# A change to a kernel

A Trainium2 kernel in raw Bass. Each change is traced through the code before it is run; then its result is given, and at the end why.

## The inputs

From the reference program:

~~~python
kernel_name = 'mk_decoder_postln_d1_seqx_r4_6a3bc6'
~~~

The reference program's inputs, by name, type and shape:

~~~text
x: float32 [64, 128, 256]
ctx_1024: float32 [64, 128, 256]
L0_attn_Wq: float32 [256, 256]
L0_attn_Wk: float32 [256, 256]
L0_attn_Wv: float32 [256, 256]
L0_attn_Wf: float32 [256, 256]
L0_attn_bf: float32 [256]
L0_attn_Wg: float32 [256, 256]
L0_attn_Wout: float32 [256, 256]
L0_attn_gamma: float32 [256]
L0_attn_beta: float32 [256]
L0_xattn_Wq: float32 [256, 256]
L0_xattn_bq: float32 [256]
L0_xattn_Wk: float32 [256, 256]
L0_xattn_bk: float32 [256]
L0_xattn_Wv: float32 [256, 256]
L0_xattn_bv: float32 [256]
L0_xattn_Wo: float32 [256, 256]
L0_xattn_bo: float32 [256]
L0_ffn_w_gate: float32 [768, 256]
L0_ffn_w_up: float32 [768, 256]
L0_ffn_w_down: float32 [256, 768]
~~~

## The kernel

This version passes the check below. Parts that the changes do not touch are left out, as marked.

~~~python
from contextlib import ExitStack
import concourse.bass as bass
from concourse import mybir
ALU = mybir.AluOpType
ACT = mybir.ActivationFunctionType
AX = mybir.AxisListType
F32 = mybir.dt.float32
# ... lines 8 to 13 stand in the diff
H, HD = 16, 16
KC = D // P
HALF = 2
HH = H // HALF
FF = 768
FC = FF // P
QBLOCK = 32
EPS = 1e-5
MAGIC = 12582912.0
MAGIC16 = 192.0
QMAX = 32767.0
TINY = 1e-12
SIG_TOP = 65535.0 / 65536.0
class Chain:
    def __init__(self, eng, sem, start=0):
        self.eng, self.sem, self.start, self.n = eng, sem, start, 0
    def did(self, ins):
        ins.then_inc(self.sem, 1)
        self.n += 1
    def wait(self):
        self.eng.wait_ge(self.sem, self.start + self.n)
    def wait_apart(self, seen):
        self.wait()
        self.eng.sem_inc(seen, 1)
# ... lines 38 to 40 left out
def setup_block(nc, t, w):
    with ExitStack() as ctx:
        def sb(name, shape, dt=F32):
            return ctx.enter_context(nc.sbuf_tensor(name, shape, dt))
        def sem(name):
            return ctx.enter_context(nc.semaphore(name))
# ... lines 47 to 61 left out
        loaded = sem("setup_loaded")
# ... lines 63 to 65 left out
        turned = sem("setup_turned")
        taken = sem("setup_taken")
        row_made = sem("setup_row_made")
        NT = 16 // 4 + 2 * FC * KC // 4 + KC * FC // 4
        with nc.Block() as block:
# ... lines 71 to 91 left out
            def _(pool):
                nc.gpsimd.memset(t["ident"][:], 0.0).then_inc(ident_set, 1)
                pool.wait_ge(ident_set, 1)
                nc.gpsimd.affine_select(out=t["ident"][:], in_=t["ident"][:], compare_op=ALU.not_equal, fill=1.0,
                                        base=0, pattern=[[-1, P]], channel_multiplier=1).then_inc(ident_set, 1)
            @block.vector
            def _(dve):
# ... lines 99 to 118 left out
                for raw_, s_, r_, ci, nch in ((rawf, su, ru, cu, 2 * FC), (rawd, sd, rd, cd, KC)):
                    flat = raw_.rearrange("p a c d -> p (a c d)") if raw_ is rawf else raw_.rearrange("p c d -> p (c d)")
                    blocks = flat.rearrange("p (n q) -> p n q", q=QBLOCK)
                    nb = blocks.shape[1]
# ... lines 123 to 127 left out
                    top = t["top_u"] if raw_ is rawf else cdm
# ... lines 129 to 146 left out
                for i in range(4):
                    src = bank()
                    V.tensor_copy(t["w_x"][:, i].rearrange("p k o -> p (k o)"), src[:]).then_inc(taken, 1)
                for hi, lo in ([(t["w_uh"], t["w_ul"])] * (2 * FC * KC // 4) + [(t["w_dh"], t["w_dl"])] * (KC * FC // 4)):
                    src = bank()
# ... lines 152 to 161 left out
                V.tensor_copy(t["top_d"][:], tps[1][:, 0:D]).then_inc(taken, 1)
            @block.tensor
            def _(pe):
                T = nc.tensor
# ... lines 166 to 190 left out
def recurrence_block(nc, t, x_d, o_d):
    T = 8
# ... lines 193 to 198 left out
    IJ = HD * HD
    KEPT = HH - 1
    with ExitStack() as ctx:
        def sb(name, shape, dt=F32):
            return ctx.enter_context(nc.sbuf_tensor(name, shape, dt))
        def sem(name):
            return ctx.enter_context(nc.semaphore(name))
# ... lines 206 to 209 left out
        last = sb("rec_last", [P, IJ * (T + 1)])
# ... lines 211 to 226 left out
        stored = [sem(f"stored{i}") for i in range(2)]
        zeroed = sem("rec_zeroed")
        CR = 2
# ... lines 230 to 244 left out
        with nc.Block() as block:
            @block.sync
            def _(sp):
                for u in range(2):
                    sp.sem_inc(stored[u], 32)
                def load(pair, slot):
                    for k in range(2):
                        sp.dma_start(xin[k * B:(k + 1) * B, slot, :], x_d[:, bass.ds(pair * 2 + k, 1), :]
                                     .rearrange("b a d -> b (a d)")).then_inc(x_loaded[slot], 16)
# ... lines 254 to 402 left out
def attention_block(nc, t, x_d, ctx_d, o_d):
    NP = B // 2
    CR = 2
    NV, NG = 4, 2
    with ExitStack() as ctx:
        def sb(name, shape, dt=F32):
            return ctx.enter_context(nc.sbuf_tensor(name, shape, dt))
        def sem(name):
            return ctx.enter_context(nc.semaphore(name))
        def bank(name):
            return ctx.enter_context(nc.psum_tensor(name, [P, 512], F32))
# ... lines 414 to 466 left out
        with nc.Block() as block:
            @block.sync
            def _(sp):
                def load(pair, slot):
                    rows = bass.ds(2 * pair, 2)
                    for dst, src in ((xs, x_d), (cs, ctx_d), (os_, o_d)):
                        sp.dma_start(dst[:, slot], src[rows].rearrange("b t d -> t b d")).then_inc(a_loaded[slot], 16)
# ... lines 474 to 480 left out
            def _(pe):
                T = nc.tensor
# ... lines 483 to 511 left out
                def shift(n):
                    pe.wait_ge(q["m_ready"], n + 1)
                    wait_if(pe, q["mt_ready"], n)
                    T.transpose(F2H, t["mparts"].rearrange("p a h -> p (a h)"), t["ident_b"][:]).then_inc(q["mt_made"], 1)
# ... lines 516 to 601 left out
            def _(act):
                A = nc.scalar
# ... lines 604 to 617 left out
                def step(p, s, before, front, attn):
# ... lines 619 to 624 left out
                    if attn:
                        act.wait_ge(q["q_flat"], 2 * p)
                        for kc in range(KC):
                            for v in range(NV + NG, HH):
                                A.activation(qm[:, 1 - s, kc, :, v], qT[:, kc].rearrange("p (b n) -> p b n", b=2), ACT.Copy,
                                             scale=t["own"][:, v:v + 1]).then_inc(q["q_maska"], 1)
                    if front:
# ... lines 632 to 635 left out
                        for kc in range(KC):
                            A.activation(ogb[:, kc], F0[:, kc * 2 * P:(kc + 1) * 2 * P], ACT.Identity,
                                         bias=t["beta"][:, kc:kc + 1], scale=t["gamma"][:, kc:kc + 1]).then_inc(q["ogb_ready"], 1)
                    if attn:
                        shift_out(n0)
                    if front:
                        act.wait_ge(q["k_made"], p + 1)
                        for kc in range(KC):
                            A.activation(kT[:, s, kc], F1[:, kc * 2 * P:(kc + 1) * 2 * P], ACT.Identity,
                                         bias=t["bk"][:, kc:kc + 1]).then_inc(q["k_ready"], 1)
# ... lines 646 to 655 left out
                    if front:
# ... lines 657 to 659 left out
                        for kc in range(KC):
                            A.activation(qT[:, kc], F1[:, kc * 2 * P:(kc + 1) * 2 * P], ACT.Identity,
                                         bias=t["bq"][:, kc:kc + 1], scale=1.0 / HD ** 0.5).then_inc(q["q_flat"], 1)
                steps(act, step)
            @block.vector
            def _(dve):
# ... lines 666 to 668 left out
                KF, KA = 5, 6
                def maxima(n, c):
                    for g in range(4):
                        dve.wait_ge(q["s_made"], 4 * n + g + 1)
                        V.tensor_reduce(mneg[:, 4 * g:4 * g + 4], SB[g % 2].rearrange("p (h k) -> p h k", h=4),
                                        AX.X, ALU.max, negate=True).then_inc(q["s_taken"], 1)
                    dve.wait_ge(q["s_taken"], CR + 4 * n + 4)
                    c.did(V.tensor_copy(t["mparts"][:, 0], mneg[:]))
                    c.wait()
                    V.tensor_tensor(t["mparts"][:, 1], mneg[:], t["mparts"][:, 0], ALU.subtract).then_inc(q["m_ready"], 1)
# ... lines 679 to 684 left out
                def residual(n, s, b):
                    dve.wait_ge(q["wo_made"], n + 1)
                    V.tensor_tensor(res2[:], BA[:, 0:D], x1b[:, s, b], ALU.add).then_inc(q["res2_ready"], 1)
                def finish(n, c):
# ... lines 689 to 695 left out
                    x2 = t["x2"][:, bass.ds(n, 1), :].rearrange("p a d -> p (a d)")
# ... lines 697 to 715 left out
                def step(p, s, before, front, attn):
                    n0, so = 2 * p - 2, 1 - s
                    cf = Chain(dve, q["a_front"], KF * p)
# ... lines 719 to 742 left out
                    if front:
                        dve.wait_ge(q["wout_made"], p + 1)
                        V.tensor_tensor(res1.rearrange("p b d -> p (b d)"), xs[:, s].rearrange("p b d -> p (b d)"),
                                        F1[:], ALU.add).then_inc(q["res1_ready"], 1)
# ... lines 747 to 753 left out
                    if front:
                        dve.wait_ge(q["q_flat"], 2 * p + 2)
                        for kc in range(KC):
                            for v in range(NV):
                                V.tensor_scalar(qm[:, s, kc, :, v], qT[:, kc].rearrange("p (b n) -> p b n", b=2),
                                                t["own"][:, v:v + 1], None, ALU.mult).then_inc(q["q_maskv"], 1)
# ... lines 760 to 766 left out
            def _(pool):
                G = nc.gpsimd
                def power(var, v, mv, rs, rstd):
                    pool.wait_ge(var, v)
                    G.tensor_tensor(rs, mv, t["half_pow"][:, 0:rs.shape[1]], ALU.pow).then_inc(rstd, 1)
                def step(p, s, before, front, attn):
                    n0 = 2 * p - 2
                    if has_next(p, front):
                        power(q["var_o"], p + 2, mv_o[:, :, 1], rs_o[:], q["rstd_o"])
                    if front:
                        power(q["var_1"], p + 1, mv_1[:, :, 1], rs_1[:], q["rstd_1"])
                        pool.wait_ge(q["x1_ready"], 2 * p + 2)
                        G.tensor_tensor(x1b[:, s], x1[:], t["bo"][:].unsqueeze(1).to_broadcast([P, 2, D]),
                                        ALU.add).then_inc(q["x1b_ready"], 1)
                    if attn:
                        power(q["var_2"], n0 + 1, mv_2[:, 1:2], rs_2[:], q["rstd_2"])
                    if front:
                        pool.wait_ge(q["q_flat"], 2 * p + 2)
                        pool.sem_inc(q["masks_seen"], 1)
                        for kc in range(KC):
                            for v in range(NV, NV + NG):
                                G.tensor_scalar(qm[:, s, kc, :, v], qT[:, kc].rearrange("p (b n) -> p b n", b=2),
                                                t["own"][:, v:v + 1], 0.0, ALU.mult, ALU.add).then_inc(q["q_maskg"], 1)
                    if attn:
                        power(q["var_2"], n0 + 2, mv_2[:, 1:2], rs_2[:], q["rstd_2"])
                power(q["var_o"], 1, mv_o[:, :, 1], rs_o[:], q["rstd_o"])
                steps(pool, step)
def feedforward_block(nc, t, g_d, u_d, out_d):
# ... lines 795 to 810 stand in the diff
        sc = sb("ff_scales", [P, 16])
        cf = sb("ff_coef", [P, 2 * FC])
        early = ExitStack()
        xq = early.enter_context(nc.sbuf_tensor("ff_xq", [P, NT, 2, KC, TOK], F16))
        S_X, R_X, S_U, S_G, R_U, R_G, S_2, R_2, K_2, S_UO, R_O, K_O = range(12)
        def one(i):
            return sc[:, i:i + 1]
        banks = [ctx.enter_context(nc.psum_tensor(f"ff_bank{i}", [P, 512], F32)) for i in range(6)]
        turnb = [ctx.enter_context(nc.psum_tensor(f"ff_turn{i}", [P, 1024], F16)) for i in range(2)]
        def weights(part, kc, a, c):
            return t[part][:, ((kc * 2 + a) * FC + c) * P:((kc * 2 + a) * FC + c + 1) * P]
        def chunk_products(T, bank_, a, c, tile, done):
            terms = [(wp, xp, kc) for kc in range(KC) for wp, xp in (("w_uh", 0), ("w_uh", 1), ("w_ul", 0))]
            for i, (wp, xp, kc) in enumerate(terms):
# ... lines 825 to 838 stand in the diff
                    V = nc.vector
                    v = Chain(dve, q["vchain"])
                    v.did(V.tensor_reduce(top1[:, 0:1], t["x2_top"][:], AX.X, ALU.max))
                    v.wait()
                    dve.sem_inc(q["part"], 1)
                    dve.wait_ge(q["all"], 1)
                    v.did(V.tensor_scalar(one(S_X), topa[:, 0:1], 1.0 / QMAX, TINY, ALU.mult, ALU.max))
                    v.wait()
# ... lines 847 to 879 stand in the diff
                    v.wait()
                    v.did(V.tensor_reduce(top1[:], topr.rearrange("p (a c) -> p a c", a=2), AX.X, ALU.max))
                    v.wait()
                    dve.sem_inc(q["part"], 1)
                    dve.wait_ge(q["all"], 2)
                    v.did(V.tensor_scalar(topa[:], topa[:], one(S_X), 1.0 / QMAX, ALU.mult, ALU.mult))
                    v.wait()
                    v.did(V.tensor_scalar(sc[:, S_U:S_G + 1], topa[:], TINY, None, ALU.max))
                    v.wait()
                    v.did(V.reciprocal(sc[:, R_U:R_G + 1], sc[:, S_U:S_G + 1]))
                    v.wait()
# ... lines 891 to 893 left out
                    v.wait()
                @block.gpsimd
                def _(pool):
                    pool.wait_ge(q["part"], 1)
                    nc.gpsimd.partition_all_reduce(topa[:, 0:1], top1[:, 0:1], P, RMAX).then_inc(q["all"], 1)
                    pool.wait_ge(q["part"], 2)
                    nc.gpsimd.partition_all_reduce(topa[:], top1[:], P, RMAX).then_inc(q["all"], 1)
                @block.tensor
                def _(pe):
# ... lines 903 to 909 stand in the diff
                                for b in range(BT):
                                    m = T.transpose(turnb[part][:, (kc * BT + b) * P:(kc * BT + b + 1) * P],
                                                    src[:, s, b * D + kc * P:b * D + (kc + 1) * P], t["ident_h"][:])
                            m.then_inc(q["turned"], 1)
                    def products(n):
                        pe.wait_ge(q["kept"], 2 + 2 * n + 2)
                        tile = xq[:, bass.ds(n, 1)].rearrange("p a h k n -> p (a h) k n")
                        for k in range(2 * FC):
                            pe.wait_ge(q["maxed"], n * 2 * FC + k + 1)
                            chunk_products(T, banks[k % 6], k // FC, k % FC, tile, q["made"])
                    turn(0, 0)
                    with pe.Fori(0, NT // 2 - 1) as j:
                        for u in range(2):
                            turn(2 * j + u + 1, (u + 1) % 2)
                            products(2 * j + u)
                    turn(NT - 1, 1)
                    products(NT - 2)
# ... lines 927 to 953 stand in the diff
                        with pe.Fori(0, NT) as n:
                            tile = xq[:, bass.ds(n, 1)].rearrange("p a h k n -> p (a h) k n")
                            for c in range(FC):
                                pe.wait_ge(q["rounded"], n * FC + c + 1)
                                chunk_products(nc.tensor, banks[c], a, c, tile, q["made"])
# ... lines 959 to 1060 stand in the diff
                            v.wait()
                            v.did(V.tensor_scalar(topa[:, 1:2], topa[:, 0:1], one(K_O), 1.0 / QMAX, ALU.mult, ALU.mult))
                            v.wait()
                            v.did(V.tensor_scalar(one(S_UO), topa[:, 1:2], TINY, None, ALU.max))
                            v.wait()
                            v.did(V.reciprocal(one(R_O), one(S_UO)))
# ... lines 1067 to 1094 stand in the diff
        early.close()
# ... lines 1096 to 1116 stand in the diff
                    for s in range(2):
                        sp.sem_inc(stored[s], 16)
                    def load(n, s):
                        sp.dma_start(pin[:, s], u_d[bass.ds(n, 1)].rearrange("a p n -> (a p) n")).then_inc(loaded[s], 16)
                    def store(n, s):
                        sp.wait_ge(q["outs"], BT + BT * (n + 1))
                        sp.dma_start(out_d[bass.ds(n * BT, BT)].rearrange("b t d -> t b d"), ob[:, s]).then_inc(stored[s], 16)
# ... lines 1124 to 1134 stand in the diff
                        store(n, n % 2)
                    for s in range(2):
                        sp.wait_ge(stored[s], 16 + 8 * NT)
# ... lines 1138 to 1153 stand in the diff
                    pe.sem_inc(q["made"], 4)
                    with pe.Fori(0, NT // 2) as j:
                        for u in range(2):
                            n = 2 * j + u
                            pe.wait_ge(q["low"], 4 + 2 * n + 2)
                            for b in range(BT):
                                bank_ = banks[2 * u + b // 2][:, b % 2 * D:(b % 2 + 1) * D]
                                if b % 2 == 0:
                                    pe.wait_ge(q["scaled"], 2 * n + b // 2 + 1)
                                i = 0
                                for c in range(FC):
                                    at = slice(c * TOK + b * S, c * TOK + (b + 1) * S)
                                    for xp, wp in ((hi, "w_dh"), (hi, "w_dl"), (lo, "w_dh")):
                                        m = T.matmul(bank_, xp[:, u, at], t[wp][:, c * D:(c + 1) * D],
                                                     start=(i == 0), stop=(i == 3 * FC - 1))
                                        i += 1
                                if b % 2 == 1:
                                    m.then_inc(q["made"], 1)
# ... lines 1172 to 1215 stand in the diff
                        for b in range(BT):
                            c.did(V.bn_aggr(mv[:, s, b], st[:, s, b]))
# ... lines 1218 to 1245 stand in the diff
            return ctx.enter_context(nc.sbuf_tensor(name, shape, dt))
        NT = B * S // 512
        stats_seen = ctx.enter_context(nc.semaphore("stats_seen"))
        o_d = nc.dram_tensor("rec_scratch", (B, S, D), F32).ap()
        g_d = nc.dram_tensor("gate_scratch", (NT, P, FC * 512), F32).ap()
        u_d = nc.dram_tensor("product_scratch", (NT, P, FC * 512), F32).ap()
        t = {
            "ident": sb("ident", [P, P]), "ident_b": sb("ident_b", [P, P], BF16), "ident_h": sb("ident_h", [P, P], F16),
# ... lines 1254 to 1257 left out
            "x2": sb("x2", [P, B, D]), "x2_top": sb("x2_top", [P, B]),
        }
        with ExitStack() as early:
            def se(name, shape, dt=F32):
                return early.enter_context(nc.sbuf_tensor(name, shape, dt))
# ... lines 1263 to 1299 left out
~~~

## The check

Each version is built for the chip and then run in the instruction-level simulator with its race detector on. The run must end, and the outputs must be finite and agree with the reference within bounds. A version can fail by a data race, a semaphore race, a deadlock, NaN or inf, wrong values, a read of memory that it has not written, or a refusal by the build. The simulator fills memory that was never written with NaN and refuses most reads of bytes that still belong to an earlier tile. The race detector takes semaphore waits and drains, with what follows from them, as order. Queue order serves between TensorE's matmuls and transposes, except in the row-tile case below; on another engine it does not order a compute instruction's write after an earlier compute instruction's read, whatever the distance. It also counts as data races, when nothing orders them, two engines on one PSUM bank and 32-partition quadrant, reads included; two matmuls from different row tiles of one tiling mode into one bank and quadrant; and two Pool instructions in which different Q7 cores both read or both write the same 16 partitions, the cores being counted from each operand's start partition. A wait on an engine's compute instruction covers its earlier compute instructions. Most reads of SBUF or PSUM bytes last written under another tensor's name are refused, padding included.

## Change 1, to the kernel above

~~~diff
--- before.py
+++ after.py
@@ -8,6 +8,7 @@
 F16 = mybir.dt.float16
 BF16 = mybir.dt.bfloat16
 I16 = mybir.dt.int16
+U16 = mybir.dt.uint16
 RMAX = bass.bass_isa.ReduceOp.max
 P = 128
 B, S, D = 64, 128, 256
@@ -795,16 +796,17 @@
     TOK = 512
     NT = B * S // TOK
     BT = TOK // S
-    CR = 2
-    NS = 4
     HC = FC // 2
-    U = 4
+    NG = 2 * NT
+    W = HC * TOK
+    I_MULT = 65536.0
     with ExitStack() as ctx:
         def sb(name, shape, dt=F32):
             return ctx.enter_context(nc.sbuf_tensor(name, shape, dt))
         def sem(name):
             return ctx.enter_context(nc.semaphore(name))
         top = sb("ff_top", [P, 2 * FC, NT])
+        topg = sb("ff_topg", [P, NG])
         topr = sb("ff_topr", [P, 2 * FC])
         top1 = sb("ff_top1", [P, 2])
         topa = sb("ff_topa", [P, 2])
@@ -825,14 +827,12 @@
                 m = T.matmul(bank_[:], weights(wp, kc, a, c), tile[:, xp, kc],
                              start=(i == 0), stop=(i == len(terms) - 1))
             m.then_inc(done, 1)
-        def low16(ap):
-            return ap.bitcast(I16).rearrange("p (n two) -> p n two", two=2)[:, :, 0]
         with ExitStack() as c1:
-            xr = c1.enter_context(nc.sbuf_tensor("s1_round", [P, 2, BT * D], F32))
+            xi = c1.enter_context(nc.sbuf_tensor("s1_whole", [P, 2, BT * D], I16))
             xh = c1.enter_context(nc.sbuf_tensor("s1_high", [P, 2, BT * D], F16))
             xl = c1.enter_context(nc.sbuf_tensor("s1_low", [P, 2, BT * D], F16))
             q = {n: c1.enter_context(nc.semaphore("s1_" + n)) for n in
-                 "part all vchain split turned kept made maxed".split()}
+                 "part all vchain whole high low turned kept made maxed".split()}
             with nc.Block() as block:
                 @block.vector
                 def _(dve):
@@ -847,33 +847,32 @@
                     v.did(V.reciprocal(one(R_X), one(S_X)))
                     v.wait()
                     dve.sem_inc(q["maxed"], 6)
-                    BASE = 3
-                    def split(n, s, base):
-                        w = Chain(dve, q["vchain"], base)
+                    def whole(n, s):
+                        V.tensor_scalar(xi[:, s], t["x2"][:, bass.ds(n * BT, BT), :].rearrange("p b d -> p (b d)"),
+                                        one(R_X), None, ALU.mult).then_inc(q["whole"], 1)
+                    def low(n, s):
+                        dve.wait_ge(q["high"], n + 1)
                         dve.wait_ge(q["turned"], 2 * n + 2)
-                        w.did(V.tensor_scalar(xr[:, s], t["x2"][:, bass.ds(n * BT, BT), :].rearrange("p b d -> p (b d)"),
-                                              one(R_X), MAGIC, ALU.mult, ALU.add))
-                        w.wait()
-                        w.did(V.tensor_scalar(xh[:, s], xr[:, s], MAGIC, None, ALU.subtract))
-                        w.wait()
-                        V.scalar_tensor_tensor(xl[:, s], xr[:, s], MAGIC, xh[:, s], ALU.subtract,
-                                               ALU.subtract).then_inc(q["split"], 1)
-                    def maxima(n):
+                        V.tensor_tensor(xl[:, s], xi[:, s], xh[:, s], ALU.subtract).then_inc(q["low"], 1)
+                    def maxima(n, u, ahead):
                         for k in range(2 * FC):
                             dve.wait_ge(q["made"], n * 2 * FC + k + 1)
                             V.tensor_reduce(top[:, k, bass.ds(n, 1)], banks[k % 6][:], AX.X, ALU.max,
                                             apply_absolute_value=True).then_inc(q["maxed"], 1)
-                    split(0, 0, BASE)
-                    split(1, 1, BASE + 2)
+                            if ahead and k == 1:
+                                whole(n + 2, u)
+                            if ahead and k == 5:
+                                low(n + 2, u)
+                    whole(0, 0)
+                    whole(1, 1)
+                    low(0, 0)
+                    low(1, 1)
                     with dve.Fori(0, (NT - 2) // 2) as j:
                         for u in range(2):
-                            n = 2 * j + u
-                            maxima(n)
-                            split(n + 2, u, BASE + 4 + 4 * j + 2 * u)
-                    maxima(NT - 2)
-                    maxima(NT - 1)
+                            maxima(2 * j + u, u, True)
+                    maxima(NT - 2, 0, False)
+                    maxima(NT - 1, 1, False)
                     dve.wait_ge(q["maxed"], 6 + NT * 2 * FC)
-                    v = Chain(dve, q["vchain"], BASE + 2 * NT)
                     v.did(V.tensor_reduce(topr[:], top[:], AX.X, ALU.max))
                     v.wait()
                     v.did(V.tensor_tensor(topr[:], topr[:], t["top_u"][:], ALU.mult))
@@ -903,7 +902,7 @@
                     T = nc.tensor
                     pe.sem_inc(q["turned"], 4)
                     def turn(n, s):
-                        pe.wait_ge(q["split"], n + 1)
+                        pe.wait_ge(q["low"], n + 1)
                         for part, src in ((0, xh), (1, xl)):
                             pe.wait_ge(q["kept"], 2 * n + part + 1)
                             for kc in range(KC):
@@ -927,27 +926,37 @@
                     products(NT - 1)
                 @block.scalar
                 def _(act):
+                    A = nc.scalar
                     act.sem_inc(q["kept"], 2)
-                    with act.Fori(0, NT) as n:
+                    def high(n, s):
+                        act.wait_ge(q["whole"], n + 1)
+                        act.wait_ge(q["turned"], 2 * n + 1)
+                        A.activation(xh[:, s], xi[:, s], ACT.Copy).then_inc(q["high"], 1)
+                    def keep(n):
                         for part in range(2):
                             act.wait_ge(q["turned"], 4 + 2 * n + part + 1)
-                            nc.scalar.activation(xq[:, bass.ds(n, 1), part].rearrange("p a k n -> p (a k n)"),
-                                                 turnb[part][:], ACT.Copy).then_inc(q["kept"], 1)
+                            A.activation(xq[:, bass.ds(n, 1), part].rearrange("p a k n -> p (a k n)"),
+                                         turnb[part][:], ACT.Copy).then_inc(q["kept"], 1)
+                    high(0, 0)
+                    high(1, 1)
+                    with act.Fori(0, (NT - 2) // 2) as j:
+                        for u in range(2):
+                            keep(2 * j + u)
+                            high(2 * j + u + 2, u)
+                    keep(NT - 2)
+                    keep(NT - 1)
         def middle_sweep(name, a, scratch, pre):
             with ExitStack() as c2:
                 def sb2(nm, shape, dt=F32):
                     return c2.enter_context(nc.sbuf_tensor(name + nm, shape, dt))
-                r = sb2("round", [P, NS, TOK])
-                rf = sb2("whole", [P, NS, TOK])
-                other = sb2("other", [P, NS, TOK])
-                ob = sb2("out", [P, 2, HC * TOK])
-                ib = sb2("in", [P, 2, HC * TOK]) if pre else None
+                whole = sb2("whole", [P, 2, W], I16)
+                other = sb2("other", [P, 2, W], I16 if pre else U16)
+                src = sb2("in" if pre else "sigmoid", [P, 2, W])
+                ob = sb2("out", [P, 2, W])
                 q = {n_: c2.enter_context(nc.semaphore(name + n_)) for n_ in
-                     "made seen rounded floated sigged ready backed chain outs maxed part all".split()}
+                     "made rounded sourced fixed prod maxed chain part all seen".split()}
                 loaded, stored = ([c2.enter_context(nc.semaphore(f"{name}{n_}{i}")) for i in range(2)]
                                   for n_ in ("loaded", "stored"))
-                def place(i, k):
-                    return i * U + k // FC, k % FC, k % NS
                 with nc.Block() as block:
                     @block.tensor
                     def _(pe):
@@ -959,102 +968,75 @@
                     @block.scalar
                     def _(act):
                         A = nc.scalar
-                        def sigmoid(i, k):
-                            n, c, z = place(i, k)
-                            act.wait_ge(q["rounded"], 6 + n * FC + c + 1)
-                            act.wait_ge(q["outs"], n * FC + c + 1)
-                            A.activation(other[:, z], low16(r[:, z]), ACT.Sigmoid,
-                                         scale=one(S_G)).then_inc(q["sigged"], 1)
-                        def floats(i, k):
-                            n, c, z = place(i, k)
-                            act.wait_ge(q["rounded"], 6 + n * FC + c + 1)
-                            act.wait_ge(q["outs"], n * FC + c + 1)
-                            A.activation(rf[:, z], r[:, z], ACT.Copy, bias=-MAGIC).then_inc(q["floated"], 1)
-                        def back(i, k):
-                            n, c, z = place(i, k)
-                            act.wait_ge(q["ready"], n * FC + c + 1)
-                            A.activation(other[:, z], other[:, z], ACT.Copy,
-                                         bias=-(MAGIC if pre else MAGIC16)).then_inc(q["backed"], 1)
-                        first = floats if pre else sigmoid
-                        with act.Fori(0, NT // U) as i:
-                            first(i, 0)
-                            for k in range(U * FC):
-                                if k + 1 < U * FC:
-                                    first(i, k + 1)
-                                back(i, k)
+                        act.sem_inc(q["rounded"], FC)
+                        act.sem_inc(q["prod"], 2)
+                        act.sem_inc(q["fixed"], 2)
+                        def rounds(n, s):
+                            act.wait_ge(q["prod"], 2 * n + s + 1)
+                            for k in range(HC):
+                                c = s * HC + k
+                                act.wait_ge(q["made"], n * FC + c + 1)
+                                A.activation(whole[:, s, k * TOK:(k + 1) * TOK], banks[c][:], ACT.Copy,
+                                             scale=cf[:, a * FC + c:a * FC + c + 1]).then_inc(q["rounded"], 1)
+                        def sigmoid(n, s):
+                            act.wait_ge(q["rounded"], FC + n * FC + (s + 1) * HC)
+                            act.wait_ge(q["fixed"], 2 * n + s + 1)
+                            A.activation(src[:, s], whole[:, s], ACT.Sigmoid, scale=one(S_G)).then_inc(q["sourced"], 1)
+                        with act.Fori(0, NT) as n:
+                            rounds(n, 0)
+                            rounds(n, 1)
+                            if not pre:
+                                sigmoid(n, 0)
+                                sigmoid(n, 1)
                     @block.gpsimd
                     def _(pool):
                         G = nc.gpsimd
-                        def floats(i, k):
-                            n, c, z = place(i, k)
-                            pool.wait_ge(q["rounded"], 6 + n * FC + c + 1)
-                            pool.wait_ge(q["outs"], n * FC + c + 1)
-                            pool.sem_inc(q["seen"], 1)
-                            G.tensor_scalar(rf[:, z], r[:, z], 1.0, -MAGIC, ALU.mult,
-                                            ALU.add).then_inc(q["floated"], 1)
-                        with pool.Fori(0, NT // U) as i:
-                            if not pre:
-                                floats(i, 0)
-                            for k in range(U * FC):
-                                n, c, z = place(i, k)
-                                if not pre and k + 1 < U * FC:
-                                    floats(i, k + 1)
-                                if c % HC == 0:
-                                    pool.wait_ge(stored[c // HC], 16 * (n + 1))
-                                    pool.wait_ge(q["maxed"], n * FC + c + HC)
-                                pool.wait_ge(q["floated"], n * FC + c + 1)
-                                pool.wait_ge(q["backed"], n * FC + c + 1)
-                                G.tensor_tensor(ob[:, c // HC, c % HC * TOK:(c % HC + 1) * TOK], other[:, z],
-                                                rf[:, z], ALU.mult).then_inc(q["outs"], 1)
+                        with pool.Fori(0, NT) as n:
+                            for s in range(2):
+                                if pre:
+                                    pool.wait_ge(loaded[s], 16 * (n + 1))
+                                else:
+                                    pool.wait_ge(q["sourced"], 2 * n + s + 1)
+                                pool.wait_ge(q["prod"], 2 * n + s + 1)
+                                pool.sem_inc(q["seen"], 1)
+                                G.tensor_scalar(other[:, s], src[:, s], one(K_2) if pre else I_MULT, 0.0,
+                                                ALU.mult, ALU.add).then_inc(q["fixed"], 1)
                         pool.wait_ge(q["part"], 1)
                         nc.gpsimd.partition_all_reduce(topa[:, 0:1], top1[:, 0:1], P, RMAX).then_inc(q["all"], 1)
                     @block.vector
                     def _(dve):
                         V = nc.vector
-                        dve.sem_inc(q["rounded"], 6)
-                        dve.sem_inc(q["outs"], NS)
-                        dve.sem_inc(q["maxed"], FC)
-                        def rounded(i, k):
-                            n, c, z = place(i, k)
-                            dve.wait_ge(q["made"], n * FC + c + 1)
-                            dve.wait_ge(q["outs"], n * FC + c + 1)
-                            V.tensor_scalar(r[:, z], banks[c][:], cf[:, a * FC + c:a * FC + c + 1], MAGIC,
-                                            ALU.mult, ALU.add).then_inc(q["rounded"], 1)
-                        def factor(i, k):
-                            n, c, z = place(i, k)
+                        def product(n, s):
+                            dve.wait_ge(q["fixed"], 2 + 2 * n + s + 1)
                             if pre:
-                                if c % HC == 0:
-                                    dve.wait_ge(loaded[c // HC], 16 * (n + 1))
-                                V.tensor_scalar(other[:, z], ib[:, c // HC, c % HC * TOK:(c % HC + 1) * TOK],
-                                                one(K_2), MAGIC, ALU.mult, ALU.add).then_inc(q["ready"], 1)
-                            else:
-                                dve.wait_ge(q["sigged"], n * FC + c + 1)
-                                V.tensor_scalar(other[:, z], other[:, z], SIG_TOP, MAGIC16,
-                                                ALU.min, ALU.add).then_inc(q["ready"], 1)
-                        def largest(i, k):
-                            n, c, z = place(i, k)
-                            dve.wait_ge(q["outs"], NS + n * FC + c + 1)
-                            V.tensor_reduce(top[:, c, bass.ds(n, 1)], ob[:, c // HC, c % HC * TOK:(c % HC + 1) * TOK],
+                                dve.wait_ge(q["rounded"], FC + n * FC + (s + 1) * HC)
+                            dve.wait_ge(q["maxed"], 2 * n + s + 1)
+                            dve.wait_ge(stored[s], 16 * (n + 1))
+                            V.tensor_tensor(ob[:, s], whole[:, s], other[:, s], ALU.mult).then_inc(q["prod"], 1)
+                        def largest(n, s):
+                            dve.wait_ge(q["prod"], 2 + 2 * n + s + 1)
+                            V.tensor_reduce(topg[:, bass.ds(2 * n + s, 1)], ob[:, s],
                                             AX.X, ALU.max, apply_absolute_value=True).then_inc(q["maxed"], 1)
-                        with dve.Fori(0, NT // U) as i:
-                            for k in range(U * FC + 4):
-                                for stage, late in ((rounded, 0), (factor, 2), (largest, 4)):
-                                    if 0 <= k - late < U * FC:
-                                        stage(i, k - late)
-                        dve.wait_ge(q["maxed"], FC + NT * FC)
+                        dve.sem_inc(q["maxed"], 2)
+                        with dve.Fori(0, NT) as n:
+                            product(n, 0)
+                            product(n, 1)
+                            largest(n, 0)
+                            largest(n, 1)
+                        dve.wait_ge(q["maxed"], 2 + NG)
                         v = Chain(dve, q["chain"])
-                        v.did(V.tensor_reduce(top1[:, 0:1], top[:, 0:FC].rearrange("p c n -> p (c n)"), AX.X, ALU.max))
+                        v.did(V.tensor_reduce(top1[:, 0:1], topg[:], AX.X, ALU.max))
                         v.wait()
                         dve.sem_inc(q["part"], 1)
                         dve.wait_ge(q["all"], 1)
                         if not pre:
-                            v.did(V.tensor_scalar(topa[:, 1:2], topa[:, 0:1], one(S_G), 1.0 / QMAX, ALU.mult, ALU.mult))
+                            v.did(V.tensor_scalar(topa[:, 1:2], topa[:, 0:1], one(S_G), 1.0 / (I_MULT * QMAX), ALU.mult, ALU.mult))
                             v.wait()
                             v.did(V.tensor_scalar(one(S_2), topa[:, 1:2], TINY, None, ALU.max))
                             v.wait()
                             v.did(V.reciprocal(one(R_2), one(S_2)))
                             v.wait()
-                            v.did(V.tensor_scalar(one(K_2), one(R_2), one(S_G), None, ALU.mult))
+                            v.did(V.tensor_scalar(one(K_2), one(R_2), one(S_G), 1.0 / I_MULT, ALU.mult, ALU.mult))
                             v.wait()
                         else:
                             v.did(V.tensor_scalar(one(K_O), one(S_U), one(S_2), None, ALU.mult))
@@ -1067,28 +1049,32 @@
                             v.wait()
                             v.did(V.tensor_scalar(one(K_O), one(K_O), one(R_O), None, ALU.mult))
                             v.wait()
+                            v.did(V.tensor_scalar(t["top_d"][:], t["top_d"][:], one(S_UO), None, ALU.mult))
+                            v.wait()
                     @block.sync
                     def _(sp):
                         for s in range(2):
                             sp.sem_inc(stored[s], 16)
                         def part(d, n, s):
-                            return d[bass.ds(n, 1), :, s * HC * TOK:(s + 1) * HC * TOK].rearrange("a p n -> (a p) n")
+                            return d[bass.ds(n, 1), :, s * W:(s + 1) * W].rearrange("a p n -> (a p) n")
                         def load(n, s):
-                            sp.dma_start(ib[:, s], part(scratch[0], n, s)).then_inc(loaded[s], 16)
+                            sp.dma_start(src[:, s], part(scratch[0], n, s)).then_inc(loaded[s], 16)
                         def store(n, s):
-                            sp.wait_ge(q["outs"], NS + FC * n + HC * (s + 1))
+                            sp.wait_ge(q["prod"], 2 + 2 * n + s + 1)
                             sp.dma_start(part(scratch[1], n, s), ob[:, s]).then_inc(stored[s], 16)
                         if pre:
                             load(0, 0)
                             load(0, 1)
                         with sp.Fori(0, NT - 1) as n:
                             for s in range(2):
+                                if pre:
+                                    sp.wait_ge(q["fixed"], 2 + 2 * n + s + 1)
+                                    load(n + 1, s)
                                 store(n, s)
-                                if pre:
-                                    load(n + 1, s)
                         store(NT - 1, 0)
                         store(NT - 1, 1)
                         for s in range(2):
+                            sp.wait_ge(q["maxed"], 2 + NG)
                             sp.wait_ge(stored[s], 16 + 16 * NT)
         middle_sweep("s2_", 1, (None, g_d), False)
         middle_sweep("s3_", 0, (g_d, u_d), True)
@@ -1096,21 +1082,22 @@
         with ExitStack() as c4:
             def sb4(nm, shape, dt=F32):
                 return c4.enter_context(nc.sbuf_tensor("s4_" + nm, shape, dt))
-            W = FC * TOK
-            pin = sb4("in", [P, 2, W])
-            whole = sb4("whole", [P, 2, W])
-            halves = (slice(0, W // 2), slice(W // 2, W))
-            hi = sb4("high", [P, 2, W], F16)
-            lo = sb4("low", [P, 2, W], F16)
+            WT = FC * TOK
+            pin = sb4("in", [P, 2, WT])
+            whole = sb4("whole", [P, 2, WT], I16)
+            hi = sb4("high", [P, 2, WT], F16)
+            lo = sb4("low", [P, 2, WT], F16)
             y = sb4("y", [P, 2, BT * D])
             st = sb4("st", [P, 2, BT, 6])
             mv = sb4("mv", [P, 2, BT, 2])
             rs = sb4("rs", [P, 2, BT])
+            nb = sb4("nb", [P, 2, BT])
             ob = sb4("out", [P, 2, BT, D])
             q = {n_: c4.enter_context(nc.semaphore("s4_" + n_)) for n_ in
-                 "rounded high floated low made scaled var rstd outs chain".split()}
+                 "whole high low made scaled added var rstd shift outs chain".split()}
             loaded, stored = ([c4.enter_context(nc.semaphore(f"s4_{n_}{i}")) for i in range(2)]
                               for n_ in ("loaded", "stored"))
+            halves = (slice(0, WT // 2), slice(WT // 2, WT))
             with nc.Block() as block:
                 @block.sync
                 def _(sp):
@@ -1124,11 +1111,11 @@
                     load(0, 0)
                     load(1, 1)
                     for n in (0, 1):
-                        sp.wait_ge(q["floated"], n + 1)
+                        sp.wait_ge(q["whole"], n + 1)
                         load(n + 2, n)
                     with sp.Fori(0, NT // 2 - 2) as j:
                         for u in range(2):
-                            sp.wait_ge(q["floated"], 2 * j + u + 3)
+                            sp.wait_ge(q["whole"], 2 * j + u + 3)
                             load(2 * j + u + 4, u)
                             store(2 * j + u, u)
                     for n in range(NT - 4, NT):
@@ -1138,16 +1125,26 @@
                 @block.scalar
                 def _(act):
                     A = nc.scalar
-                    with act.Fori(0, NT // 2) as j:
+                    act.sem_inc(q["outs"], BT)
+                    def high(n, u):
+                        act.wait_ge(q["whole"], n + 1)
+                        act.wait_ge(q["made"], 2 * n + 2)
+                        for h in halves:
+                            A.activation(hi[:, u, h], whole[:, u, h], ACT.Copy).then_inc(q["high"], 1)
+                    def normed(n, s, before):
+                        act.wait_ge(stored[s], 16 * (before + 1))
+                        act.wait_ge(q["shift"], n + 1)
+                        for b in range(BT):
+                            A.activation(ob[:, s, b], y[:, s, b * D:(b + 1) * D], ACT.Identity, bias=nb[:, s, b:b + 1],
+                                         scale=rs[:, s, b:b + 1]).then_inc(q["outs"], 1)
+                    high(0, 0)
+                    high(1, 1)
+                    with act.Fori(0, NT // 2 - 1) as j:
                         for u in range(2):
-                            n = 2 * j + u
-                            act.wait_ge(q["rounded"], n + 1)
-                            act.wait_ge(q["low"], 2 * n + 2)
-                            A.activation(whole[:, u], pin[:, u], ACT.Copy, bias=-MAGIC).then_inc(q["floated"], 1)
-                            act.wait_ge(q["floated"], n + 1)
-                            act.wait_ge(q["made"], 2 * n + 2)
-                            for h in halves:
-                                A.activation(hi[:, u, h], whole[:, u, h], ACT.Copy).then_inc(q["high"], 1)
+                            high(2 * j + u + 2, u)
+                            normed(2 * j + u, u, j)
+                    normed(NT - 2, 0, NT // 2 - 1)
+                    normed(NT - 1, 1, NT // 2 - 1)
                 @block.tensor
                 def _(pe):
                     T = nc.tensor
@@ -1172,44 +1169,40 @@
                 @block.gpsimd
                 def _(pool):
                     G = nc.gpsimd
-                    def low(n, s):
-                        for i, h in enumerate(halves):
-                            pool.wait_ge(q["high"], 2 * n + i + 1)
-                            G.tensor_tensor(lo[:, s, h], whole[:, s, h], hi[:, s, h], ALU.subtract).then_inc(q["low"], 1)
+                    def add(n, s):
+                        pool.wait_ge(q["scaled"], 4 + 2 * n + 2)
+                        G.tensor_tensor(y[:, s], y[:, s], t["x2"][:, bass.ds(n * BT, BT), :].rearrange("p b d -> p (b d)"),
+                                        ALU.add).then_inc(q["added"], 1)
                     def power(n, s):
                         pool.wait_ge(q["var"], n + 1)
                         G.tensor_tensor(rs[:, s], mv[:, s, :, 1], t["half_pow"][:, 0:BT], ALU.pow).then_inc(q["rstd"], 1)
-                    pool.sem_inc(q["low"], 4)
-                    low(0, 0)
-                    with pool.Fori(0, NT // 2 - 1) as j:
+                    with pool.Fori(0, NT // 2) as j:
                         for u in range(2):
-                            low(2 * j + u + 1, 1 - u)
+                            add(2 * j + u, u)
                             power(2 * j + u, u)
-                    low(NT - 1, 1)
-                    power(NT - 2, 0)
-                    power(NT - 1, 1)
                 @block.vector
                 def _(dve):
                     V = nc.vector
                     dve.sem_inc(q["scaled"], 4)
-                    dve.sem_inc(q["outs"], BT)
-                    PER = 1 + 2 * BT
-                    def rounded(s, before):
+                    dve.sem_inc(q["low"], 4)
+                    PER = 2 * BT
+                    def rounded(n, s, before):
                         dve.wait_ge(loaded[s], 16 * (before + 1))
-                        V.tensor_scalar(pin[:, s], pin[:, s], one(K_O), MAGIC, ALU.mult, ALU.add).then_inc(q["rounded"], 1)
-                    def residual(n, s):
-                        c = Chain(dve, q["chain"], n * PER)
+                        V.tensor_scalar(whole[:, s], pin[:, s], one(K_O), None, ALU.mult).then_inc(q["whole"], 1)
+                    def low(n, s):
+                        for i, h in enumerate(halves):
+                            dve.wait_ge(q["high"], 2 * n + i + 1)
+                            V.tensor_tensor(lo[:, s, h], whole[:, s, h], hi[:, s, h], ALU.subtract).then_inc(q["low"], 1)
+                    def scaled(n, s):
                         wait_if(dve, q["outs"], BT * n)
                         for i in range(2):
                             dve.wait_ge(q["made"], 4 + 2 * n + i + 1)
                             V.tensor_tensor(y[:, s, i * 2 * D:(i + 1) * 2 * D].rearrange("p (b d) -> p b d", b=2),
                                             banks[2 * s + i].rearrange("p (b d) -> p b d", b=2),
                                             t["top_d"][:].unsqueeze(1).to_broadcast([P, 2, D]), ALU.mult).then_inc(q["scaled"], 1)
-                        dve.wait_ge(q["scaled"], 4 + 2 * n + 2)
-                        c.did(V.scalar_tensor_tensor(y[:, s], y[:, s], one(S_UO),
-                                                     t["x2"][:, bass.ds(n * BT, BT), :].rearrange("p b d -> p (b d)"),
-                                                     ALU.mult, ALU.add))
-                        c.wait()
+                    def stats(n, s):
+                        c = Chain(dve, q["chain"], n * PER)
+                        dve.wait_ge(q["added"], n + 1)
                         for b in range(BT):
                             c.did(V.bn_stats(st[:, s, b], y[:, s, b * D:(b + 1) * D]))
                         c.wait_apart(t["stats_seen"])
@@ -1218,28 +1211,27 @@
                         c.wait()
                         assert c.n == PER
                         V.tensor_scalar(mv[:, s, :, 1], mv[:, s, :, 1], EPS, None, ALU.add).then_inc(q["var"], 1)
-                    def normed(n, s, before):
-                        dve.wait_ge(stored[s], 16 * (before + 1))
+                    def shift(n, s):
                         dve.wait_ge(q["rstd"], n + 1)
-                        for b in range(BT):
-                            V.tensor_scalar(ob[:, s, b], y[:, s, b * D:(b + 1) * D], mv[:, s, b, 0:1], rs[:, s, b:b + 1],
-                                            ALU.subtract, ALU.mult).then_inc(q["outs"], 1)
-                    def step(n, s, before, first=False, last=False):
-                        if not last:
-                            rounded(s, before + 1)
-                        residual(n, s)
-                        if not first:
-                            normed(n - 1, 1 - s, before - 1 + s)
-                    rounded(0, 0)
-                    rounded(1, 0)
-                    step(0, 0, 0, first=True)
-                    with dve.Fori(0, NT // 2 - 2) as j:
+                        V.scalar_tensor_tensor(nb[:, s], mv[:, s, :, 0], -1.0, rs[:, s], ALU.mult,
+                                               ALU.mult).then_inc(q["shift"], 1)
+                    def step(n, s, before, first=False, ahead=True):
+                        scaled(n, s)
+                        if ahead:
+                            rounded(n + 2, s, before + 1)
+                        stats(n, s)
+                        if ahead:
+                            low(n + 2, s)
+                        shift(n, s)
+                    rounded(0, 0, 0)
+                    rounded(1, 1, 0)
+                    low(0, 0)
+                    low(1, 1)
+                    with dve.Fori(0, NT // 2 - 1) as j:
                         for u in range(2):
-                            step(2 * j + 1 + u, 1 - u, j + u)
-                    step(NT - 3, 1, NT // 2 - 2)
-                    step(NT - 2, 0, NT // 2 - 1, last=True)
-                    step(NT - 1, 1, NT // 2 - 1, last=True)
-                    normed(NT - 1, 1, NT // 2 - 1)
+                            step(2 * j + u, u, j)
+                    step(NT - 2, 0, 0, ahead=False)
+                    step(NT - 1, 1, 0, ahead=False)
 def decoder_layer(nc, x_d, ctx_d, w, out_d):
     with ExitStack() as ctx:
         def sb(name, shape, dt=F32):
~~~

### Trace

1. The diff, hunk by hunk.
- Adds `U16`. Drops `CR`, `NS`, `U`; adds `NG`=32, `W`=1536, `I_MULT`; adds `topg` [P,32].
- Stage 1: fp32 `xr` becomes I16 `xi`; semaphores `whole`, `high`, `low` replace `split`. DVE has `whole`/`low`, ACT has `high`, and PE `turn` waits on `low`. The second `vchain` Chain goes.
- Middle sweep: `r`, `rf`, `other` rings become two-slot `whole` (I16), `other` (I16/U16), `src`, `ob`. ACT rounds from the banks, Pool fixes the factor, DVE multiplies and reduces. `top_d` is scaled by `S_UO`.
- Stage 4: `whole` becomes I16; DVE does `rounded`, `low`, `scaled`, `stats`, `shift`; Pool does `add`, `power`; ACT does `high`, `normed`. `nb`, `added`, `shift` are new.

2. Constants: B·S=8192, so NT=16, BT=4, FC=6, HC=3, KC=2. Space shrinks: the sweep's tensors go from 49152 bytes (with `ib`) to 6144+6144+12288+12288=36864, and `s4_whole` halves. Could the tensor and semaphore both named `s1_whole` clash? The passing stage 4 already had `s4_high` and `s4_low` both as tensors and as semaphores, built by the same calls.

3. Stage 1 buffers. `whole(n+2,u)` overwrites `xi[:,u]` at k==1 of `maxima(n)`, after `made` reaches 12n+2. That needs `products(n)`, which needs `kept` 2n+4, hence `turn(n)`, hence `low` n+1, hence `high` n+1. Both readers of the old `xi` have finished, DVE's own `low(n)` included. `high(n+2)` waits `turned` 2n+5 = 4+2n+1, the part-0 transposes of tile n, which read `xh` after DVE's `low(n)` has. `low(n+2)` waits 2n+6, part 1, the readers of `xl`. `low` reads `xi` after `high`, which waited on `whole`.

4. Stage 1 progress, n=0. DVE issues whole 0,1 and low 0,1. PE: `turn(0)`, `turn(1)` (kept≥3,4 from `keep(0)`), `products(0)`. ACT: `high(0)`, `high(1)`, `keep(0)`, `high(2)`; the last needs `whole`≥3, given at k=1. At k=5 `low(2)` needs only `high(2)`, while PE may run to chunk 11. Middle, n=7: `high(9)` needs whole≥10 and turned≥19; `turn(7)` brings turned to 4+15=19 first. Last: the loop's seven trips cover tiles 0 to 13 and prepare 14 and 15; PE then does `turn(15)`, `products(14)`, `products(15)`. No cycle.

5. Does `v` still count properly after the loop? Three `did` calls precede it and no split adds to `vchain`, so `v` goes on from 3. The wait on `maxed`≥6+192 covers the reads of `top`.

6. Middle sweep, buffers. `rounds(n,s)` waits `prod`≥2n+s+1; with 2 initial this means product(n-1,s) is finished. For n=1,s=0: prod≥3, one product. In s2 that product waited on `fixed`, `sourced` and the sigmoid, so ACT's read of `whole` is covered too. `sigmoid` waits `rounded` for its own writes, and `fixed`≥2n+s+1 for Pool's old read of `src`. Pool waits `prod` before overwriting `other`. In s3 `product` waits on `rounded` directly. `ob` is guarded by `maxed`≥2n+s+1 and `stored[s]`≥16(n+1). PE reuses bank c after `rounded`≥6n+c+1, tile n-1's read. SP reloads `src` only after `fixed` for tile n.

7. Progress, first trip of s2: ACT rounds both halves on the initial prod=2, then sigmoids; Pool fixes; DVE multiplies both halves, then reduces. Middle n=8: rounds(8,0) needs prod≥17, given by product(7,0), which needs nothing of tile 8. In s3 SP waits `fixed`(n,0), loads n+1, then stores (n,0); the product does not need the new load. Last: stores (15,0) and (15,1) follow the loop, and stored reaches 16+256. No cycle.

8. Can different increments meet one wait? In s3 ACT adds 2 to `prod`, then 2 to `fixed`. Pool waits only on `loaded[0]` and `prod`≥1, so its first `fixed` increments are not ordered after ACT's +2. DVE and SP wait for 3: Pool alone gives at most 2, because its third `tensor_scalar` needs prod≥3, which needs product(0,0). So 3 always requires ACT's 2 and Pool's first; 4 requires Pool's second as well. No alternative set satisfies the waits. In s2 Pool waits on `sourced`, after ACT's increment. DVE's `prod` increments follow `fixed`≥3 and thus ACT's `prod`. The order is loose in one place, but each wait has one meaning.

9. Operands and arithmetic. Pool's inputs are SBUF only. ACT reads PSUM and writes SBUF int16; DVE converts integers to fp32 inside, as the Trainium skill's VectorE page states. Inputs reach at most 32767 by construction. `xh` in fp16 holds that magnitude and `xl` holds the remainder. Can the sigmoid overflow U16? `SIG_TOP` is gone; a sigmoid above 65535.5/65536 needs a gate near 11. The Trainium skill does not say how the conversion rounds or saturates; normalised inputs make such a gate unlikely. The 65536 factor cancels: `S_2` carries 1/(I_MULT·QMAX), and `K_2` carries 1/I_MULT.

10. `top_d` is scaled once, in s3 only, after `v.wait()` behind `S_UO`; stage 4 multiplies by it without a second `S_UO`. The result matches the removed `scalar_tensor_tensor`.

11. Stage 4 buffers. `scaled(n)` waits `made`≥4+2n+2, so PE has finished tile n; that allows `rounded(n+2)` over `whole` (PE had waited for `low(n)`, which waited for `high(n)`) and `low(n+2)` over `lo`. `high(n+2)` waits `made`≥2n+6, the same point. `y[:,s]` is reused after `outs`≥4n, normed(n-2); since normed waited on `shift`, this also orders DVE's read of `mv` and the reads of `rs` and `nb` before the next writes. The Chain has 4+4=8=PER. `shift` forms -mean·rs, and Identity gives y·rs+nb.

12. Stage 4 progress. Step 0: scaled(0), rounded(2) (load(2,0) after whole≥1), stats(0) after Pool's add, low(2) after ACT's high(2), shift(0), then normed(0). Middle n=6: scaled(6) needs outs≥24, normed(4), which comes after high(6) and shift(4), both reached. rounded(8) needs load(8,0), issued in SP's third trip (j=2) after store(3); normed(3) depends on nothing from step 6. Last: steps 14 and 15 take no new tile; normed(14,0,7) and (15,1,7) wait stored≥128, seven stores plus 16. No cycle.

13. No fault was found. The riskiest new access is DVE's `whole[:, s]` overwrite in stage 4, closed by `dve.wait_ge(q["made"], 4 + 2 * n + i + 1)`. What remains is the unordered start of `fixed` in s3, which a strict detector could report, and the integer conversion. The forecast is a pass.

Verdict before the run: it passes the check (chance of passing: 73 in 100).

### Result

The version passed the check. It also gave the right result on a Trainium2 chip.

## Why change 1 passed

A near version deadlocked:

~~~text
DeadlockException: Deadlock detected!
simulate(): machine quiescent with 10 timeline(s) still parked — deadlock:
  Core 0: DVE waits for PL, PL waits for DVE.
  The program has branches, so an instruction said to be still to come may never run.
  Core 0: DVE is stuck at I-5883 (TensorScalarPtr, kernel.py:1220): s4_rstd (Sem222) is 0 and must be >= 1. PL I-5780 (TensorTensor, kernel.py:1178) would add 1, but comes 2 instructions after I-6195, where PL is stuck; 3 more instructions would add to it.
[cut]
~~~

From that version to this one:

~~~diff
--- before.py
+++ after.py
@@ -1177,12 +1177,8 @@
                         pool.wait_ge(q["var"], n + 1)
                         G.tensor_tensor(rs[:, s], mv[:, s, :, 1], t["half_pow"][:, 0:BT], ALU.pow).then_inc(q["rstd"], 1)
-                    add(0, 0)
-                    with pool.Fori(0, NT // 2 - 1) as j:
+                    with pool.Fori(0, NT // 2) as j:
                         for u in range(2):
-                            add(2 * j + u + 1, 1 - u)
+                            add(2 * j + u, u)
                             power(2 * j + u, u)
-                    add(NT - 1, 1)
-                    power(NT - 2, 0)
-                    power(NT - 1, 1)
                 @block.vector
                 def _(dve):
~~~

Stage 4's vector loop runs each tile to the end. `step(n)` issues `scaled(n)`, then `stats(n)`, whose first wait is `dve.wait_ge(q["added"], n + 1)`, then `shift(n)`, whose first wait is `dve.wait_ge(q["rstd"], n + 1)`; only then comes `scaled(n + 1)`. Pool must therefore finish `power(n)` before it waits for tile n+1. The printed loop does this: `add(2 * j + u, u)` is followed at once by `power(2 * j + u, u)`.

The near version ran Pool one tile ahead: `add(0, 0)`, then `add(1, 1)`, then `power(0, 0)`. `add(1, 1)` waits for `q["scaled"]` to reach 4+2+2=8. The first 4 are initial and `scaled(0)` brings 6; the last 2 come from `scaled(1)`, behind `shift(0)`. The message fits: DVE is stuck at I-5883 with `s4_rstd` at 0, needing 1, and the Pool instruction that would add it, I-5780, comes 2 instructions after Pool's stuck point. That this point is `add(1, 1)` follows from the code; the printed part of the message does not name Pool's wait.

The rule is from the code: an engine's wait must be met by work that does not stand behind a wait of the other engine which only work behind the first wait can meet. The passing version also gave the right result on the chip.

The trace in hindsight. The forecast was right. Step 12 decided it, but only in part: it goes from "stats(0) after Pool's add" to "shift(0)" without naming `power(0)` or the `rstd` wait, the place where the near version stopped. Step 13 then ranks the `whole` overwrite as riskiest.

False: step 4, "needs only high(2)": `low(2)` also waits `turned`≥6, already met through `keep(0)`. Step 9, "a gate near 11": ln(131071) is about 11.8.

Step 9's "unlikely" for such gates is a guess, and step 11's outs≥4n rests on `wait_if`, which is left out. The pass settles step 8's doubt about `fixed` for the detector, and step 9's conversion for the inputs run.

To carry over. When work moves between two engines that hand a tile back and forth, write both issue orders side by side and check that neither waits for tile n+1 before giving what the other needs for tile n, unless the other issues its part of tile n+1 ahead of its own wait for tile n.
